# A change to a kernel

A Trainium2 kernel in raw Bass. Each change is traced through the code before it is run; then its result is given, and at the end why.

## The inputs

From the reference program:

~~~python
kernel_name = 'mk_macaron_d2_jaxref_r8_ed6a13'
~~~

The reference program's inputs, by name, type and shape:

~~~text
L0_attn_x: float32 [4, 256, 256]
L0_attn_Wq: float32 [2048, 256]
L0_attn_Wk: float32 [512, 256]
L0_attn_Wv: float32 [512, 256]
L0_attn_Wo: float32 [256, 2048]
L0_ffn_w_gate_up: float32 [2048, 256]
L0_ffn_w_down: float32 [256, 1024]
L1_attn_W_qkv: float32 [768, 256]
L1_attn_W_o: float32 [256, 256]
L1_ffn_gate_w: float32 [8, 256]
L1_ffn_w_gate: float32 [8, 256, 176]
L1_ffn_w_up: float32 [8, 256, 176]
L1_ffn_w_down: float32 [8, 176, 256]
L1_ffn_sw_gate: float32 [256, 704]
L1_ffn_sw_up: float32 [256, 704]
L1_ffn_sw_down: float32 [704, 256]
L1_ffn_shared_gate_w: float32 [256, 1]
~~~

## The kernel

This version passes the check below. Parts that the changes do not touch are left out, as marked.

~~~python
import math
from contextlib import ExitStack
import concourse.bass as bass
from concourse import mybir
P = 128
D = 256
KD = D // P
NB = 4
S = 256
TOK = NB * S
TT = TOK // P
HALF = TOK // 2
TPH = HALF // P
UPH = 2
# ... lines 15 to 36 left out
SC1 = DH1 ** -0.5
VC1 = DH1 + 1
NG1 = H1
BLK1 = 3
EPS = 1e-5
SX = 2.0 ** 6
SW = 2.0 ** 10
SH = 2.0 ** 5
SQ = 2.0 ** 4
SP = 2.0 ** 10
A_N, B_N, C_N, D_N = GLU + D, 4 * D, GLU, D
F32, F16, BF16, I32 = mybir.dt.float32, mybir.dt.float16, mybir.dt.bfloat16, mybir.dt.int32
# ... lines 49 to 59 left out
def macaron(nc, x_in, wa_in, wb_in, wc_in, wd_in, wg_in, rope0_in, rope1_in, mask_in, idf_in,
# ... lines 61 to 63 left out
    with ctx:
        def sb(name, shape, dt):
            return ctx.enter_context(nc.sbuf_tensor(name, shape, dt))
        def sem(name):
            return ctx.enter_context(nc.semaphore(name))
# ... lines 69 to 76 left out
        WE16 = WE[:, 0:G_N * E].bitcast(F16).rearrange("p (e k s n) -> p e k s n", e=E, k=2, s=2)
        WN = WB[:, D_N * 9:D_N * 9 + N_N * (E + 1)]
        WN16 = WN[0:KH, 0:N_N * E].bitcast(F16).rearrange("p (e k s n) -> p e k s n", e=E, k=2, s=2)
        WD16 = WB[:, 0:D_N * 8].bitcast(F16).rearrange("p (c s n) -> p c s n", c=8, s=2)
        WGR = sb("WGR", [P, KD, 16], F32)
        WGS = sb("WGS", [P, 2, KD, 16], F16)
        X = sb("X", [P, TT, D], F32)
        XT = sb("XT", [P, 2, KD, TOK], F16)
# ... lines 85 to 92 left out
        NK0 = 2 * KV0 * HALF
        KVR = sb("KVR", [P, NK0 + 2 * TT * KV0 * P], F16)
        KT0 = KVR[:, 0:NK0].rearrange("p (s g t) -> p s g t", s=2, g=KV0)
# ... lines 96 to 102 stand in the diff
        QT0 = ARENA[:, 2560:3584].bitcast(F16).rearrange("p (a s n) -> p a s n", a=2, s=2)
# ... lines 104 to 110 stand in the diff
        RE = ROUT[:, 576:832].rearrange("p (a t n) -> p a t n", a=4, t=TPH)
        EQ = ROUT[:, 832:896].rearrange("p (k t e) -> p k t e", k=2, t=TPH)
        EX = ROUT[:, 896:960].rearrange("p (k t e) -> p k t e", k=2, t=TPH)
# ... lines 114 to 123 left out
        MSK = sb("MSK", [P, TT, E], F16)
# ... lines 125 to 136 left out
        MB1 = sb("MB1", [P, 2, 4], BF16)
# ... lines 138 to 149 left out
        MASK = sb("MASK", [P, P], BF16)
        IDH = sb("IDH", [P, P], F16)
        IDB = sb("IDB", [P, P], BF16)
        IDF = sb("IDF", [P, P], F32)
        ZERO = sb("ZERO", [P, P], F16)
        SWT = sb("SWT", [P, 1], F32)
        LNSP = sb("LNSP", [P, 1], F32)
# ... lines 157 to 160 left out
        PS = ctx.enter_context(nc.psum_tensor("PS", [P, 8, 512], F32))
# ... lines 162 to 182 left out
        idx_done, table_done, x_part = sem("idx_done"), sem("table_done"), sem("x_part")
# ... lines 184 to 198 left out
        pv_done, ot_hi, ot_lo, proj_done = sem("pv_done"), sem("ot_hi"), sem("ot_lo"), sem("proj_done")
        kz_zero, ones_set = sem("kz_zero"), sem("ones_set")
        qk1_in, v1_in, v1_hi, v1_lo = sem("qk1_in"), sem("v1_in"), sem("v1_hi"), sem("v1_lo")
# ... lines 202 to 208 stand in the diff
            if not isinstance(count, int) or count > 0:
                eng.wait_ge(semaphore, count)
        TILES = [JF, JF, JS, JS]
        STEPS = [0, 2 * JF, 4 * JF, 4 * JF + 2 * JS, 4 * JF + 4 * JS]
        GLU_TURN, GLU_OF = [0, 2, 3, 6], [0, 2, 3, 5]
        Y_SCALE = [0.5 / (SH * SW), 1.0 / (SQ * SW), 0.5 / (SH * SW), 0.5 / (SH * SW), 1.0 / (SQ * SW),
# ... lines 215 to 218 left out
        def turn_count(n, u):
            return UPH * TURNS.index((n, u // UPH)) + u % UPH
        def norm_count(n, u):
            return UPH * NORMS.index((n, u // UPH)) + u % UPH
        def steps_before(f, hf):
            return STEPS[f] + hf * TILES[f]
        def y_ready(eng, phase, u):
            hf = u // UPH
# ... lines 227 to 229 left out
            elif phase == 1:
                eng.wait_ge(proj_done, NS0 * hf + NS0 - 1 + u % UPH)
# ... lines 232 to 234 left out
            return f >= 2 and isinstance(j, int) and j == JS - 1
        def rows(f, j):
            return slice(0, P // 2 if last_tile(f, j) else P)
# ... lines 238 to 244 stand in the diff
            return j, WA[:, ds((j + 1) * A_N, A_N)], WA16[:, j, 0, :], WA16[:, j, 1, :], 1
        def split_b(j):
# ... lines 247 to 298 left out
        def run_glu(eng, f, hf, step, side, parts=(0, 99)):
# ... lines 300 to 309 left out
            with eng.Fori(1, pairs) as pair:
# ... lines 311 to 318 left out
        def lagged(i, x, k, n):
            if isinstance(i, int) and not 0 <= 4 * i + x - k < 4 * n:
                return None
            return (i - 1 if x < k else i), (x - k) % 4
        P0, P1 = H0 // 2, H1 // 4
# ... lines 324 to 326 left out
        def odd_bank(hf):
            return 2 * (1 - hf)
# ... lines 329 to 336 stand in the diff
            return 2 * hf + i if i < 2 else 4 + i
        @block.sync
        def _(sp):
# ... lines 340 to 358 left out
            for table in XS:
                t3 = table.rearrange("(a p) d -> p a d", p=P)
                sp.dma_start(t3[:, :, 0:D + 1], ROUT[:, 0:D + 1].rearrange("p (o n) -> p o n", o=1)
                             .broadcast_to([P, ROWS // P, D + 1])).then_inc(dma_z, 16)
# ... lines 363 to 392 left out
        def _(pool):
            pl = nc.gpsimd
            pl.memset(ZERO[:, :], 0.0).then_inc(zeroed, 1)
            pl.memset(ONES[:, :], 1.0).then_inc(zeroed, 1)
            pl.memset(NHALF[:, :], -0.5).then_inc(zeroed, 1)
            pl.memset(LNSP[:, :], math.log(SP)).then_inc(zeroed, 1)
            pl.memset(SWT[:, :], SW).then_inc(zeroed, 1)
            pool.wait_ge(zeroed, 5)
            def turn(n, hf, units=range(UPH)):
                for u in (UPH * hf + i for i in units):
                    c = norm_count(n, u)
                    pool.wait_ge(bn_done, 2 * c + 2)
                    pl.tensor_scalar(RSTD[:, u, 0, :], MV[:, u, :, 1], SX ** -2, EPS * SX ** -2,
                                     ALU.mult, ALU.add).then_inc(var_scaled, 1)
                    pool.wait_ge(var_scaled, c + 1)
                    pl.tensor_tensor(RSTD[:, u, 1, :], RSTD[:, u, 0, :], NHALF[:, :],
                                     ALU.pow).then_inc(rstd_done, 1)
            def split(c, raw, hi, lo, back):
# ... lines 411 to 415 left out
                pl.tensor_tensor(r, r, by.broadcast_to(list(r.shape)), ALU.mult).then_inc(w_scaled, 1)
                pool.wait_ge(w_scaled, c + 1)
                pl.tensor_tensor(share(lo, 1), r, share(hi, 1), ALU.subtract).then_inc(w_lo_pool, 1)
            def glu_step(f, hf, j, a):
# ... lines 420 to 422 left out
                if low_on_pool(f, hf, j):
                    pool.wait_ge(hid_hi, st + 1)
                    r = rows(f, j)
                    pl.tensor_tensor(HH[r, a, 1, :], T3[r, :], HH[r, a, 0, :], ALU.subtract).then_inc(hid_lo, 1)
# ... lines 427 to 432 left out
            def scatter(n, hf, tiles=range(TPH)):
                m = ROUTED.index((n, hf)) // 2
                pool.wait_ge(dma_z, 64)
                pool.wait_ge(idx_done, ROUTED.index((n, hf)) + 1)
                for t in (TPH * hf + i for i in tiles):
                    for k in range(2):
                        pl.indirect_dma_start(XS[m], bass.IndirectOffsetOnAxis(ap=IDX[:, k, t:t + 1], axis=0),
                                              XN[:, t // 2, t % 2, :], None,
                                              bounds_check=ROWS - 1).then_inc(scattered[hf], 16)
# ... lines 442 to 447 left out
            def prepare1(i):
# ... lines 449 to 454 left out
                pl.memset(k6[rows, heads, i % 2, :], 0.0).then_inc(kz_zero, 1)
                pool.wait_ge(kz_zero, i + 1)
                if i == 3:
                    pool.wait_ge(down_done, STEPS[2])
                    pl.memset(VB1[:, 0, :, :, DH1:], 1.0).then_inc(ones_set, 1)
                    pool.wait_ge(ones_set, 1)
                    pl.memset(VB1[:, 1, :, :, DH1:], 0.0).then_inc(ones_set, 1)
                    pool.wait_ge(ones_set, 2)
            def rope_sine(r, a):
                pool.wait_ge(rope_swap, 2 * r + 2)
                t2 = T2[:, a, :].rearrange("p (b t) -> p b t", b=2)
                pl.tensor_tensor(t2, t2, ROPE0[:, 1:2, :].broadcast_to([P, 2, S]), ALU.mult).then_inc(rope_sin, 1)
            def rope_add(r, a):
                pool.wait_ge(rope_cos, r + 1)
                pool.wait_ge(rope_sin, r + 1)
                pl.tensor_tensor(T1[:, a, :], T1[:, a, :], T2[:, a, :], ALU.add).then_inc(rope_sum, 1)
            def step0(hf, p, x):
                st, r = NS0 * hf + 4 * p + x, RU * hf + KV0 + 2 * p
                more, before = not (isinstance(p, int) and p == P0 - 1), not (isinstance(p, int) and p == 0)
# ... lines 474 to 480 left out
                pl.tensor_tensor(pr, pr, rs.broadcast_to([P, 2, S]), ALU.mult).then_inc(norm_done, 1)
                if x % 2 and more:
                    rope_sine(r + 2 + x // 2, x // 2)
            def attention0(hf, n, th):
                for i in range(KV0 + 2):
                    rope_sine(RU * hf + i, i % 2)
                    rope_add(RU * hf + i, i % 2)
                    if i == (4 if hf else 2):
                        turn(n, th)
                for x in range(4):
                    step0(hf, 0, x)
                with pool.Fori(1, P0 - 1) as p:
# ... lines 493 to 496 left out
            def rotated1(t, a):
                pool.wait_ge(rope1_mul, 3 * t + 3)
                pl.tensor_tensor(T1[:, a, :], T1[:, a, :], T2[:, a, :], ALU.add).then_inc(rope1_sum, 1)
            def qk1_low(t, a):
# ... lines 501 to 503 left out
                k4 = QK1[:, a, H1:, :].rearrange("p h (s c n) -> p h s c n", c=2, s=2)
                pl.tensor_tensor(q4[:, :, :, 1, :], t4[:, 0:H1].broadcast_to([P, H1, 2, DH1]),
# ... lines 506 to 511 stand in the diff
            pl.memset(ROUT[:, 0:D + 1], 0.0).then_inc(rows_zero, 1)
            pl.iota(IOT[:, :], [[1, 32]], base=0, channel_multiplier=0).then_inc(iota_done, 1)
            pl.iota(IDP[:, :], [[2 * P, ROWS // P + TT]], base=0, channel_multiplier=2).then_inc(iota_done, 1)
# ... lines 515 to 522 left out
            scatter(3, 1)
# ... lines 524 to 528 left out
                if i % 6 == 5:
                    prepare1(i // 6)
            turn(4, 0)
# ... lines 532 to 544 stand in the diff
                results(1, b)
        @block.scalar
        def _(act):
            sc = nc.scalar
            act.dma_start(IDF[:, :], idf_in).then_inc(dma_id, 16)
            act.dma_start(WGR[:, :, :], wg_in).then_inc(dma_wg, 16)
            act.dma_start(T3[:, 0:P], mask_in).then_inc(dma_mask, 16)
            def split(c, raw, hi, lo, back):
                after(act, w_lo, c - back + 1)
                after(act, w_lo_pool, c - back + 1)
                sc.activation(hi, raw, ACT.Copy, scale=SW).then_inc(w_hi, 1)
            def turn_high(n, hf):
                for u in range(UPH * hf, UPH * hf + UPH):
                    act.wait_ge(turned, turn_count(n, u) + 1)
                    sc.activation(XT[:, 0, :, u * S:(u + 1) * S],
                                  PS[:, turn_bank(n, u), :].rearrange("p (k t) -> p k t", k=KD),
                                  ACT.Copy).then_inc(turned_hi, 1)
            def routing(n, hf):
                m = ROUTED.index((n, hf))
                act.wait_ge(route_diff, m + 1)
                sc.activation(RE[:, 1, :, 0:E], RE[:, 0, :, 0:E], ACT.Exp).then_inc(route_act, 1)
                sc.activation(RE[:, 1, :, E:GATES], RL[:, :, E:GATES], ACT.Tanh, scale=0.5).then_inc(route_act, 1)
            def glu_step(f, hf, j, a):
# ... lines 568 to 579 left out
                sc.activation(T1[r, 0, :], PS[r, GATE[a], :], ACT.Tanh, scale=0.5 / (SX * SW)).then_inc(tanh_done, 1)
                if last_tile(f, j):
                    sc.activation(T1[r, 1, :], PS[P // 2:, GATE[a], :], ACT.Copy).then_inc(up_done, 1)
# ... lines 583 to 586 left out
                sc.activation(HH[r, a, 0, :], T3[r, :], ACT.Copy).then_inc(hid_hi, 1)
# ... lines 588 to 593 left out
            def rope_swapped(r, bank, a):
# ... lines 595 to 597 left out
                sc.activation(T2[lo, a, :], PS[hi, bank, :], ACT.Copy).then_inc(rope_swap, 1)
                sc.activation(T2[hi, a, :], PS[lo, bank, :], ACT.Copy).then_inc(rope_swap, 1)
            def rope_high(r, a, hi):
                act.wait_ge(rope_sum, r + 1)
                sc.activation(hi, T1[:, a, :], ACT.Copy).then_inc(rope_hi, 1)
            def step0(hf, p, x):
                st, r = NS0 * hf + 4 * p + x, RU * hf + KV0 + 2 * p
                more, before = not (isinstance(p, int) and p >= P0 - 1), not (isinstance(p, int) and p in (0, P0))
                if lagged(p, x, 2, P0):
                    act.wait_ge(pt_done, st - 1)
                    after(act, pv_done, st - 3)
                    bank = odd_bank(hf) + 1 if x % 2 else 6
                    sc.activation(PT0[:, x % 2, 0, :], PS[:, bank, :], ACT.Copy, scale=SP).then_inc(pt_hi, 1)
                if lagged(p, x, 0, P0):
                    act.wait_ge(shift_done, st + 1)
                    bank = odd_bank(hf) if x % 2 else 5
                    for qt in range(2):
                        sc.activation(PR0[:, x % 2, qt * S:(qt + 1) * S], PS[:, bank, qt * S:(qt + 1) * S],
                                      ACT.Exp, bias=ST[:, x % 2, 1, qt:qt + 1], scale=SC0 / SQ ** 2,
                                      accum_out=ST[:, x % 2, 2, qt:qt + 1]).then_inc(exp_done, 1)
                if lagged(p, x, 3, P0):
                    act.wait_ge(pv_done, st - 2)
                    sc.activation(OT0[:, 1 - x % 2, 0, :], PS[:, OB, 0:S], ACT.Copy, scale=1 / SP).then_inc(ot_hi, 1)
# ... lines 621 to 628 left out
            def attention0(hf, n, th):
                r = RU * hf
                def value_high(i):
                    t = TPH * hf + i
                    act.wait_ge(v_in, t + 1)
                    sc.activation(V0[:, 0, t, :], PS[:, value_bank(hf, i), :], ACT.Copy,
                                  scale=SQ / (SX * SW)).then_inc(v_hi, 1)
# ... lines 636 to 662 left out
            def values1_high(hf, i, t):
                act.wait_ge(v1_in, t + 1)
                sc.activation(VB1[:, 0, t, :, 0:DH1], PS[:, v_bank(hf, i), 0:D].rearrange("p (h n) -> p h n", n=DH1),
                              ACT.Copy, scale=SQ / (SX * SW)).then_inc(v1_hi, 1)
            def qk1_high(hf, t, a):
# ... lines 668 to 673 left out
                sc.activation(q4[:, :, :, 0, :], t4[:, 0:H1].broadcast_to([P, H1, 2, DH1]),
                              ACT.Copy).then_inc(qk1_hi, 1)
                sc.activation(k4[:, :, 0, :, :], t4[:, H1:].broadcast_to([P, H1, 2, DH1]),
                              ACT.Copy).then_inc(qk1_hi, 1)
            def copies1(hf, i, t):
# ... lines 679 to 681 left out
                sc.activation(QT1[:, :, ds(i * P, P)], q, ACT.Copy).then_inc(q1_copied, 1)
                act.wait_ge(k1_copied, t + 1)
                sc.activation(KZ1.rearrange("p (h e) t -> p h e t", e=2)[P // 2:, :, 1, ds(i * P, P)], k,
                              ACT.Copy).then_inc(q1_copied, 1)
            def expert_blocks(m):
                def tokens_high(b):
# ... lines 688 to 690 left out
                    sc.activation(XTB[:, g % 2, 0], PS[:, TXB, 0:2 * P].rearrange("p (k t) -> p k t", k=KD),
                                  ACT.Copy).then_inc(xtb_hi, 1)
                def gate_tanh(b):
# ... lines 694 to 696 left out
                    sc.activation(T1[:, g % 2, 0:I_EXP], PS[:, GUB[g % 2], 0:I_EXP], ACT.Tanh,
                                  scale=0.5 / (SX * SW)).then_inc(gu_tanh, 1)
                def result(b):
# ... lines 700 to 702 left out
                    sc.activation(YB[:, g % 3, :], PS[:, YBK[g % 2], 0:D], ACT.Copy,
                                  scale=0.5 / (SH * SW)).then_inc(ye_copied, 1)
                def hidden_high(b):
                    g = NBK * m + b
                    act.wait_ge(he_turned, g + 1)
                    after(act, ye_done, g - 1)
                    sc.activation(HTB[:, g % 2, 0], PS[0:KH, THB, 0:2 * P].rearrange("p (k t) -> p k t", k=2),
                                  ACT.Copy).then_inc(htb_hi, 1)
                tokens_high(0)
                tokens_high(1)
                for i in range(NBK + 2):
# ... lines 714 to 719 left out
                    if i + 2 < NBK:
                        tokens_high(i + 2)
                    if m == 0 and 2 <= i < 18 and i % 2 == 0:
# ... lines 723 to 750 stand in the diff
                    qk1_high(1, TPH + i, i % 2)
                act.wait_ge(kz_zero, 4)
# ... lines 753 to 765 left out
                turn_high(6, 0)
# ... lines 767 to 772 left out
            sc.activation(LNSP2[:, :], LNSP[:, :], ACT.Tanh).then_inc(table, 1)
# ... lines 774 to 777 left out
            sc.activation(WGS[:, 0, :, :], WGR[:, :, :], ACT.Copy, scale=SW).then_inc(wg_hi, 1)
# ... lines 779 to 802 left out
        def _(dve):
            v = nc.vector
            def split(c, raw, hi, lo, back):
                dve.wait_ge(w_hi, c + 1)
                v.scalar_tensor_tensor(share(lo, 0), share(raw, 0), SW, share(hi, 0), ALU.mult,
                                       ALU.subtract).then_inc(w_lo, 1)
# ... lines 809 to 840 left out
            def turn_variance(n, u):
# ... lines 842 to 844 left out
                else:
                    dve.wait_ge(dma_x[u // UPH], 16)
# ... lines 847 to 855 left out
            def turn_norm(n, hf, units=range(UPH)):
                if n == 4:
                    dve.wait_ge(scattered[hf], 16 * 2 * TPH)
                for u in (UPH * hf + i for i in units):
                    dve.wait_ge(rstd_done, norm_count(n, u) + 1)
                    for t in range(2):
                        v.tensor_scalar(XN[:, u, t, 0:D], X[:, 2 * u + t, :], MV[:, u, t, 0:1],
                                        RSTD[:, u, 1, t:t + 1], ALU.subtract, ALU.mult).then_inc(xn_done, 1)
            def turn_low(n, hf):
                for u in range(UPH * hf, UPH * hf + UPH):
                    dve.wait_ge(turned_hi, turn_count(n, u) + 1)
                    v.tensor_tensor(XT[:, 1, :, u * S:(u + 1) * S],
                                    PS[:, turn_bank(n, u), :].rearrange("p (k t) -> p k t", k=KD),
                                    XT[:, 0, :, u * S:(u + 1) * S], ALU.subtract).then_inc(turned_lo, 1)
# ... lines 870 to 947 left out
            def glu_step(f, hf, j, a):
# ... lines 949 to 959 left out
                scale = 0.5 * SH / (SX * SW) ** 2
# ... lines 961 to 998 left out
            def expert_blocks(m):
# ... lines 1000 to 1014 left out
                def hidden_low(b):
                    g = NBK * m + b
                    dve.wait_ge(htb_hi, g + 1)
                    v.tensor_tensor(HTB[:, g % 2, 1], PS[0:KH, THB, 0:2 * P].rearrange("p (k t) -> p k t", k=2),
                                    HTB[:, g % 2, 0], ALU.subtract).then_inc(htb_lo, 1)
# ... lines 1020 to 1037 left out
            def rope_cosine(r, bank, a):
                dve.wait_ge(rope_swap, 2 * r + 2)
                after(dve, rope_lo, r - 1)
                v.tensor_tensor(T1[:, a, :].rearrange("p (b t) -> p b t", b=2),
                                PS[:, bank, :].rearrange("p (b t) -> p b t", b=2),
                                ROPE0[:, 0:1, :].broadcast_to([P, 2, S]), ALU.mult).then_inc(rope_cos, 1)
            def rope_low(r, a, lo, hi):
                dve.wait_ge(rope_hi, r + 1)
                v.tensor_tensor(lo, T1[:, a, :], hi, ALU.subtract).then_inc(rope_lo, 1)
            def step0(hf, p, x):
                st, r = NS0 * hf + 4 * p + x, RU * hf + KV0 + 2 * p
                more, before = not (isinstance(p, int) and p >= P0 - 1), not (isinstance(p, int) and p in (0, P0))
                if lagged(p, x, 0, P0):
                    dve.wait_ge(scores, st + 1)
                    bank = odd_bank(hf) if x % 2 else 5
# ... lines 1053 to 1065 left out
                if lagged(p, x, 2, P0):
                    dve.wait_ge(pt_hi, st - 1)
                    bank = odd_bank(hf) + 1 if x % 2 else 6
                    v.scalar_tensor_tensor(PT0[:, x % 2, 1, :], PS[:, bank, :], SP, PT0[:, x % 2, 0, :], ALU.mult,
                                           ALU.subtract).then_inc(pt_lo, 1)
# ... lines 1071 to 1073 left out
                if lagged(p, x, 3, P0):
                    dve.wait_ge(ot_hi, st - 2)
                    v.scalar_tensor_tensor(OT0[:, 1 - x % 2, 1, :], PS[:, OB, 0:S], 1 / SP, OT0[:, 1 - x % 2, 0, :],
                                           ALU.mult, ALU.subtract).then_inc(ot_lo, 1)
            def attention0(hf, n, th):
                r = RU * hf
                def value_low(i):
                    t = TPH * hf + i
                    dve.wait_ge(v_hi, t + 1)
                    v.scalar_tensor_tensor(V0[:, 1, t, :], PS[:, value_bank(hf, i), :], SQ / (SX * SW),
                                           V0[:, 0, t, :], ALU.mult, ALU.subtract).then_inc(v_lo, 1)
# ... lines 1085 to 1118 left out
            def rotate1(hf, i, t):
# ... lines 1120 to 1124 left out
                v.tensor_tensor(T1[:, a, :].rearrange("p (h n) -> p h n", n=DH1), ps.rearrange("p (h n) -> p h n", n=DH1),
                                ROPE1[:, i % 2:i % 2 + 1, 0, :].broadcast_to([P, 2 * H1, DH1]),
                                ALU.mult).then_inc(rope1_mul, 1)
                for e in range(2):
                    v.tensor_tensor(t2[:, :, :, e], p2[:, :, :, 1 - e],
                                    sn[:, :, :, e].broadcast_to([P, 2 * H1, DH1 // 2]),
                                    ALU.mult).then_inc(rope1_mul, 1)
            def values1_low(hf, i, t):
                dve.wait_ge(v1_hi, t + 1)
                v.scalar_tensor_tensor(VB1[:, 1, t, :, 0:DH1],
                                       PS[:, v_bank(hf, i), 0:D].rearrange("p (h n) -> p h n", n=DH1),
                                       SQ / (SX * SW), VB1[:, 0, t, :, 0:DH1], ALU.mult,
                                       ALU.subtract).then_inc(v1_lo, 1)
            def copies1(hf, i, t):
                dve.wait_ge(qk1_turned, t + 1)
                k = PS[0:P // 2, TURN1B + 1, :].bitcast(F16).rearrange("p (h t) -> p h t", t=P)
                v.tensor_copy(KZ1.rearrange("p (h e) t -> p h e t", e=2)[0:P // 2, :, 0, ds(i * P, P)],
                              k).then_inc(k1_copied, 1)
            def step1(hf, p, q):
                g = NG1 * hf + 4 * p + q
# ... lines 1145 to 1170 stand in the diff
            def attention1():
                def half(hf):
                    for p in range(2):
                        for q in range(4):
                            step1(hf, p, q)
                            if (hf, p) == (0, 0) and q < 2:
                                turn_stats(4, 1, (q,))
                            if hf == 0 and p and q in (1, 3):
                                turn_norm(4, 1, (q // 2,))
                            if hf and (p, q) == (0, 0):
# ... lines 1181 to 1193 stand in the diff
                dve.wait_ge(kz_zero, 4)
                for i in range(TPH):
                    after(dve, qk1_lo, 2 * i - 2)
# ... lines 1197 to 1203 left out
                turn_low(5, 0)
# ... lines 1205 to 1222 left out
            v.tensor_copy(IDH[:, :], IDF[:, :]).then_inc(narrowed, 1)
            v.tensor_copy(IDB[:, :], IDF[:, :]).then_inc(narrowed, 1)
# ... lines 1225 to 1228 left out
            v.tensor_copy(MASK[:, :], T3[:, 0:P]).then_inc(narrowed, 1)
# ... lines 1230 to 1233 left out
            v.scalar_tensor_tensor(WGS[:, 1, :, :], WGR[:, :, :], SW, WGS[:, 0, :, :], ALU.mult,
                                   ALU.subtract).then_inc(wg_lo, 1)
# ... lines 1236 to 1269 left out
        def _(pe):
            te = nc.tensor
            def product(dst, left, right, first=True, last=True):
                for n, (a, b) in enumerate(PASSES):
                    ins = te.matmul(dst, left(a), right(b), start=first and n == 0, stop=last and n == 2,
                                    skip_group_check=True)
                return ins
            def turn(n, hf):
                for u in range(UPH * hf, UPH * hf + UPH):
                    if n == 5:
                        pe.wait_ge(o1_done, NG1 * (hf + 1))
                    else:
                        pe.wait_ge(xn_done, 2 * norm_count(n, u) + 2)
                    for t in range(2):
                        for k in range(KD):
                            src = O1S[:, 2 * u + t, k * P:(k + 1) * P] if n == 5 else XN[:, u, t, k * P:(k + 1) * P]
                            ins = te.transpose(PS[:, turn_bank(n, u), k * S + t * P:k * S + (t + 1) * P], src, IDF[:, :])
                    ins.then_inc(turned, 1)
# ... lines 1288 to 1290 left out
            def route_logits(n, hf):
                pe.wait_ge(turned_lo, turn_count(n, UPH * hf + 1) + 1)
# ... lines 1293 to 1300 left out
            def prefix(n, hf):
# ... lines 1302 to 1305 left out
                te.matmul(out8[:, 0:TPH * E], LOW[:, :], mine.rearrange("p t e -> p (t e)"), start=True, stop=False,
                          skip_group_check=True)
# ... lines 1308 to 1431 left out
            def step0(hf, p, x):
                st, r = NS0 * hf + 4 * p + x, RU * hf + KV0 + 2 * p
                a = x % 2
                if lagged(p, x, 0, P0):
# ... lines 1436 to 1439 left out
                    bank = odd_bank(hf) if a else 5
                    for qt in range(2):
# ... lines 1442 to 1444 left out
                        if qt == 0:
                            te.matmul(PS[:, bank, P:S], IDB[:, :], MASK[:, :], start=False, stop=True,
                                      skip_group_check=True)
                    ins.then_inc(scores, 1)
                if lagged(p, x, 2, P0):
                    pe.wait_ge(norm_done, st - 1)
                    after(pe, pt_lo, st - 3)
                    bank = odd_bank(hf) + 1 if a else 6
# ... lines 1453 to 1475 left out
            def attention0(hf, n, th):
# ... lines 1477 to 1485 left out
                pe.wait_ge(turned_lo, turn_count(1, UPH * hf + 1) + 1)
# ... lines 1487 to 1508 left out
                for x in range(4):
                    if x == 1:
                        pe.wait_ge(turned_lo, turn_count(n, UPH * th + 1) + 1)
# ... lines 1512 to 1519 left out
            def queries_keys1(hf, i, t):
                for k in range(KD):
                    ins = product(PS[:, QK1B + i % 2, :].rearrange("p (c n) -> p c n", c=2),
# ... lines 1523 to 1525 left out
            def values1(hf, i, t):
                for k in range(KD):
                    ins = product(PS[:, v_bank(hf, i), 0:D], lambda s: XT[:, s, k, ds(t * P, P)],
                                  lambda s: WD16[:, 3 * k + 2, s, :], k == 0, k == KD - 1)
                ins.then_inc(v1_in, 1)
            def turn_qk(hf, t, a):
                pe.wait_ge(qk1_lo, 2 * t + 2)
                for x in range(H1):
                    src = QK1[:, a, :, :].rearrange("p h n -> p (h n)")[:, x * P:(x + 1) * P]
                    dst = PS[:, TURN1B + x // (H1 // 2), :].bitcast(F16)
# ... lines 1536 to 1596 stand in the diff
                    with pe.Fori(1, P1 - 1) as p:
                        for q in range(4):
# ... lines 1599 to 1607 stand in the diff
                        pe.wait_ge(turned_lo, turn_count(5, u) + 1)
                        for t in range(2):
                            for k in range(KD):
                                ins = product(y_tiles(u)[:, t, :],
# ... lines 1612 to 1624 left out
                for i in range(TPH):
                    after(pe, q1_copied, 2 * i)
# ... lines 1627 to 1630 left out
                        pe.wait_ge(v1_lo, i + 1)
                        values1(0, i + 2, i + 2)
                pe.wait_ge(q1_copied, 2 * TPH)
# ... lines 1634 to 1640 stand in the diff
                values1(1, 1, TPH + 1)
                output(0)
                turn_tile(0)
# ... lines 1644 to 1650 left out
                turn(6, 0)
                turn_tile(2)
                route_logits(6, 0)
# ... lines 1654 to 1660 stand in the diff
            def left_down(f, hf):
                return lambda: None, lambda: last_down(f, hf)
            def last_steps0():
# ... lines 1664 to 1666 left out
            def keep_busy(n):
                for _ in range(n):
                    te.matmul(PS[:, GATE[0], :], ZERO[:, :], ONES[:, :],
# ... lines 1670 to 1673 left out
            turn(0, 0)
# ... lines 1675 to 1724 left out
def _tables(np):
    f = np.float32
    scale = f(SQ / (SX * SW))
# ... lines 1728 to 1761 left out
~~~

## The check

Each version is built for the chip and then run in the instruction-level simulator with its race detector on. The run must end, and the outputs must be finite and agree with the reference within bounds. A version can fail by a data race, a semaphore race, a deadlock, NaN or inf, wrong values, a read of memory that it has not written, or a refusal by the build. The simulator fills memory that was never written with NaN and refuses most reads of bytes that still belong to an earlier tile. The race detector takes semaphore waits and drains, with what follows from them, as order. Queue order serves between TensorE's matmuls and transposes, except in the row-tile case below; on another engine it does not order a compute instruction's write after an earlier compute instruction's read, whatever the distance. It also counts as data races, when nothing orders them, two engines on one PSUM bank and 32-partition quadrant, reads included; two matmuls from different row tiles of one tiling mode into one bank and quadrant; and two Pool instructions in which different Q7 cores both read or both write the same 16 partitions, the cores being counted from each operand's start partition. A wait on an engine's compute instruction covers its earlier compute instructions. Most reads of SBUF or PSUM bytes last written under another tensor's name are refused, padding included.

## Change 1, to the kernel above

~~~diff
--- before.py
+++ after.py
@@ -96,7 +96,7 @@
         V0 = KVR[:, NK0:].rearrange("p (s t n) -> p s t n", s=2, t=TT)
         KZ1 = KVR[:, 0:H1 * HALF].rearrange("p (h t) -> p h t", h=H1)
         QT1 = KVR[:, H1 * HALF:].rearrange("p (h t) -> p h t", t=HALF)
-        ARENA = sb("ARENA", [P, 3584], F32)
+        ARENA = sb("ARENA", [P, 4608], F32)
         PR0 = ARENA[:, 0:1024].rearrange("p (a n) -> p a n", a=2)
         PT0 = ARENA[:, 1024:2048].bitcast(F16).rearrange("p (a s n) -> p a s n", a=2, s=2)
         OT0 = ARENA[:, 2048:2560].bitcast(F16).rearrange("p (a s n) -> p a s n", a=2, s=2)
@@ -104,7 +104,7 @@
         HH = ARENA[:, 0:1024].bitcast(F16).rearrange("p (a s n) -> p a s n", a=2, s=2)
         QK1 = ARENA[:, 0:2048].bitcast(F16).rearrange("p (a h n) -> p a h n", a=2, h=2 * H1)
         PR1 = ARENA[:, 0:1536].rearrange("p (a n) -> p a n", a=2)
-        PT1 = ARENA[:, 1536:3072].bitcast(F16).rearrange("p (a s n) -> p a s n", a=2, s=2)
+        PT1 = ARENA[:, 1536:4608].bitcast(F16).rearrange("p (a s n) -> p a s n", a=4, s=2)
         ROUT = sb("ROUT", [P, 1536], F32)
         RC = ROUT[:, 0:512].rearrange("p (a t e f) -> p a t e f", a=2, t=TPH, e=E)
         RL = ROUT[:, 512:576].rearrange("p (t n) -> p t n", t=TPH)
@@ -202,7 +202,7 @@
         rope1_mul, rope1_sum, qk1_hi, qk1_lo = (sem(n) for n in ("rope1_mul", "rope1_sum", "qk1_hi", "qk1_lo"))
         qk1_turned, q1_copied, k1_copied = sem("qk1_turned"), sem("q1_copied"), sem("k1_copied")
         scores1, shift1_done, shifted1 = (sem(n) for n in ("scores1", "shift1_done", "shifted1"))
-        exp1_done, pt1_done, pt1_hi, pt1_lo = (sem(n) for n in ("exp1_done", "pt1_done", "pt1_hi", "pt1_lo"))
+        exp1_done, pt1_hi, pt1_lo = (sem(n) for n in ("exp1_done", "pt1_hi", "pt1_lo"))
         pv1_done, recip1_done, o1_done, proj1_done = (sem(n) for n in ("pv1_done", "recip1_done", "o1_done", "proj1_done"))
         block = ctx.enter_context(nc.Block())
         def after(eng, semaphore, count):
@@ -238,7 +238,7 @@
         def weights(f):
             return WA16 if f < 2 else WC16
         def turn_bank(n, u):
-            return u - UPH if n == 4 and u >= UPH else u
+            return u
         def y_tiles(u):
             return PS[:, u, :].rearrange("p (t n) -> p t n", t=2)
         def split_a(j):
@@ -329,8 +329,8 @@
         QK1B, TURN1B = 4, 6
         def v_bank(hf, i):
             return 2 * hf + i % 2
-        def pt1_part(a, s, i):
-            return PT1[:, a, s, i * BLK1 * P:(i + 1) * BLK1 * P]
+        def exp_bank(a):
+            return 4 + 2 * a
         def up_bank(f, a):
             return UP + a
         def value_bank(hf, i):
@@ -506,6 +506,21 @@
                                  q4[:, :, :, 0, :], ALU.subtract).then_inc(qk1_lo, 1)
                 pl.tensor_tensor(k4[:, :, 1, :, :], t4[:, H1:].broadcast_to([P, H1, 2, DH1]),
                                  k4[:, :, 0, :, :], ALU.subtract).then_inc(qk1_lo, 1)
+            def step1(hf, p, q):
+                g = NG1 * hf + 4 * p + q
+                pool.wait_ge(exp1_done, g + 1)
+                pl.tensor_tensor(PT1[:, q, 1, :], PR1[:, q % 2, :], PT1[:, q, 0, :], ALU.subtract).then_inc(pt1_lo, 1)
+            def half1(hf):
+                for p in range(2):
+                    for q in range(4):
+                        step1(hf, p, q)
+                        if (hf, p) == (0, 0) and q < 2:
+                            turn(4, 1, (q,))
+                        if hf and p * 4 + q in (3, 5, 7):
+                            scatter(6, 0, ((p * 4 + q) // 2 - 1,))
+                with pool.Fori(2, P1) as p:
+                    for q in range(4):
+                        step1(hf, p, q)
             turn(0, 0)
             split(*split_a(0))
             split(*split_a(1))
@@ -532,13 +547,14 @@
             for i in range(TPH):
                 rotated1(i, i % 2)
                 qk1_low(i, i % 2)
-            turn(4, 1)
+            half1(0)
             for i in range(TPH):
                 rotated1(TPH + i, i % 2)
                 qk1_low(TPH + i, i % 2)
                 if i == 1:
                     turn(6, 0)
-            scatter(6, 0)
+            half1(1)
+            scatter(6, 0, (3,))
             run_glu(pool, 3, 0, glu_step, glu_side)
             scatter(6, 1)
             for b in range(NBK):
@@ -723,28 +739,25 @@
                         split(*split_d(i // 2 - 1))
             def step1(hf, p, q):
                 g = NG1 * hf + 4 * p + q
-                if lagged(p, q, 2, P1):
-                    after(act, pv1_done, g - 3)
-                    for i in range(2):
-                        act.wait_ge(pt1_done, 2 * g - 3 + i)
-                        sc.activation(pt1_part(q % 2, 0, i), PS[:, 6 + i, 0:BLK1 * P], ACT.Copy).then_inc(pt1_hi, 1)
-                if lagged(p, q, 0, P1):
-                    act.wait_ge(shifted1, g + 1)
-                    bank = 4 if q % 2 else 2 * hf
-                    sc.activation(PR1[:, q % 2, :].rearrange("p (b n) -> p b n", b=2),
-                                  PS[:, bank:bank + 2, 0:384], ACT.Exp, bias=LNSP[:, :],
-                                  scale=SC1 / SQ ** 2).then_inc(exp1_done, 1)
+                act.wait_ge(shifted1, g + 1)
+                bank = exp_bank(q % 2)
+                after(act, pv1_done, g - 3)
+                sc.activation(PT1[:, q, 0, :].rearrange("p (b n) -> p b n", b=2), PS[:, bank:bank + 2, 0:384], ACT.Exp,
+                              bias=LNSP[:, :], scale=SC1 / SQ ** 2).then_inc(pt1_hi, 1)
+                after(act, pt1_lo, g - 1)
+                sc.activation(PR1[:, q % 2, :].rearrange("p (b n) -> p b n", b=2), PS[:, bank:bank + 2, 0:384], ACT.Exp,
+                              bias=LNSP[:, :], scale=SC1 / SQ ** 2).then_inc(exp1_done, 1)
             def attention1():
                 def half(hf):
                     for q in range(4):
                         step1(hf, 0, q)
-                    with act.Fori(1, P1) as p:
+                    with act.Fori(1, P1 - 1) as p:
                         for q in range(4):
                             step1(hf, p, q)
-                    step1(hf, P1, 0)
-                    if hf == 0:
-                        turn_high(4, 1)
-                    step1(hf, P1, 1)
+                    for q in range(4):
+                        step1(hf, P1 - 1, q)
+                        if (hf, q) == (0, 1):
+                            turn_high(4, 1)
                     turn_high(5, hf)
                 def high(i):
                     values1_high(1, i, TPH + i)
@@ -1145,26 +1158,16 @@
                 a = q % 2
                 if lagged(p, q, 0, P1):
                     dve.wait_ge(scores1, g + 1)
-                    bank = 4 if a else 2 * hf
+                    bank = 2 * hf
                     for qt, cols in ((0, slice(0, P)), (1, slice(P, 3 * P))):
                         v.tensor_reduce(MB1[:, a, 2 * qt:2 * qt + 2], PS[:, bank:bank + 2, cols], AX.X, ALU.max,
                                         negate=True).then_inc(shift1_done, 1)
-                item, turned_item = lagged(p, q, 3, P1), lagged(p, q, 2, P1)
-                def low(i):
-                    dve.wait_ge(pt1_hi, 2 * g - 3 + i)
-                    v.tensor_tensor(pt1_part(a, 1, i), PS[:, 6 + i, 0:BLK1 * P], pt1_part(a, 0, i),
-                                    ALU.subtract).then_inc(pt1_lo, 1)
-                if turned_item:
-                    low(0)
-                if item:
+                if item := lagged(p, q, 3, P1):
                     b = 1 - a
-                    o = PS[:, odd_bank(hf) + b, 0:128].rearrange("p (t n) -> p t n", t=4)
+                    o = PS[:, 2 * hf + b, 384:512].rearrange("p (t n) -> p t n", t=4)
                     r1 = R1[:, b, :].rearrange("p (t n) -> p t n", n=1)
                     dve.wait_ge(pv1_done, g - 2)
                     v.reciprocal(r1, o[:, :, DH1:VC1]).then_inc(recip1_done, 1)
-                if turned_item:
-                    low(1)
-                if item:
                     dve.wait_ge(recip1_done, g - 2)
                     v.tensor_tensor(O1S[:, TPH * hf:TPH * hf + 4, ds((4 * item[0] + item[1]) * DH1, DH1)],
                                     o[:, :, 0:DH1], r1.broadcast_to([P, 4, DH1]), ALU.mult).then_inc(o1_done, 1)
@@ -1181,13 +1184,15 @@
                                 routing_slots(6, 0)
                             if hf and (p, q) == (1, 0):
                                 routing_weights(6, 0)
-                    with dve.Fori(2, P1) as p:
+                    with dve.Fori(2, P1 - 1) as p:
                         for q in range(4):
                             step1(hf, p, q)
+                    for q in range(4):
+                        step1(hf, P1 - 1, q)
+                        if (hf, q) == (0, 1):
+                            turn_low(4, 1)
                     for q in range(3):
                         step1(hf, P1, q)
-                        if (hf, q) == (0, 0):
-                            turn_low(4, 1)
                 def rotate(i):
                     dve.wait_ge(qk1_lo, 2 * (TPH + i) - 2)
                     rotate1(1, i, TPH + i)
@@ -1536,61 +1541,68 @@
                     y = x % (H1 // 2)
                     ins = te.transpose(dst[:, y * P:(y + 1) * P], src, IDH[:, :])
                 ins.then_inc(qk1_turned, 1)
+            def diagonal(bank):
+                return PS[:, bank, 0:BLK1 * P].rearrange("p (b n) -> p b n", b=BLK1)[:, 0:BLK1:2, :]
+            def twice(x):
+                return x.rearrange("p (o n) -> p o n", o=1).broadcast_to([P, 2, P])
             def scores_of(hf, p, q):
-                bank = 4 if q % 2 else 2 * hf
-                after(pe, exp1_done, NG1 * hf + 4 * p + q - 1)
                 for i in range(2):
+                    bank = 2 * hf + i
                     for qt, c0 in ((0, 0), (1, P)):
-                        te.matmul(PS[:, bank + i, c0:c0 + (qt + 1) * P],
+                        te.matmul(PS[:, bank, c0:c0 + (qt + 1) * P],
                                   QT1[:, 2 * p + q // 2, i * S + qt * P:i * S + (qt + 1) * P],
                                   KZ1[:, 4 * p + q, i * S:i * S + (qt + 1) * P], start=qt == 0, stop=False,
                                   skip_group_check=True)
-                        ins = te.matmul(PS[:, bank + i, 2 * c0:2 * c0 + P], IDB[:, :], MASK[:, :], start=False,
-                                        stop=False, skip_group_check=True)
+                    ins = te.matmul(diagonal(bank), IDB[:, :], twice(MASK[:, :]), start=False, stop=True,
+                                    skip_group_check=True)
                 ins.then_inc(scores1, 1)
+            def turned_scores(hf, p, q):
+                after(pe, exp1_done, NG1 * hf + 4 * p + q - 1)
+                for i in range(2):
+                    bank = exp_bank(q % 2) + i
+                    for kt in range(2):
+                        te.matmul(PS[:, bank, 2 * kt * P:2 * P + kt * P],
+                                  KZ1[:, 4 * p + q, i * S + kt * P:i * S + (kt + 1) * P],
+                                  QT1[:, 2 * p + q // 2, i * S + kt * P:(i + 1) * S], start=kt == 0, stop=False,
+                                  skip_group_check=True)
+                    te.matmul(diagonal(bank), MASK[:, :], twice(IDB[:, :]), start=False, stop=False,
+                              skip_group_check=True)
             def step1(hf, p, q):
                 g = NG1 * hf + 4 * p + q
                 a = q % 2
-                bank = 4 if a else 2 * hf
-                if lagged(p, q, 2, P1):
-                    pe.wait_ge(exp1_done, g - 1)
+                if lagged(p, q, 0, P1):
+                    pe.wait_ge(shift1_done, 2 * g + 2)
                     for i in range(2):
-                        after(pe, pt1_lo, 2 * g - 5 + i)
-                        for j in range(BLK1):
-                            ins = te.transpose(PS[:, 6 + i, j * P:(j + 1) * P],
-                                               PR1[:, a, (BLK1 * i + j) * P:(BLK1 * i + j + 1) * P], IDF[:, :])
-                        ins.then_inc(pt1_done, 1)
-                if item := lagged(p, q, 3, P1):
-                    h, b = 4 * item[0] + item[1], 1 - a
-                    pe.wait_ge(pt1_lo, 2 * g - 4)
+                        bank = exp_bank(a) + i
+                        for qt in range(2):
+                            shift = MB1[:, a, 2 * qt + i:2 * qt + i + 1].broadcast_to([P, P])
+                            ins = te.matmul(PS[:, bank, qt * P:(1 + 2 * qt) * P], shift,
+                                            twice(IDB[:, :]) if qt else IDB[:, :], start=False, stop=qt == 1,
+                                            skip_group_check=True)
+                    ins.then_inc(shifted1, 1)
+                ahead = (p, q + 1) if q < 3 else (p + 1, 0)
+                more = lagged(ahead[0], ahead[1], 0, P1)
+                if more:
+                    scores_of(hf, *ahead)
+                if item := lagged(p, q, 2, P1):
+                    h, b = 4 * item[0] + item[1], a
+                    pe.wait_ge(pt1_lo, g - 1)
                     for i in range(2):
                         for qt in range(2):
                             for kt in range(qt + 1):
                                 blk = BLK1 * i + qt + kt
-                                c0 = (2 * i + qt) * 32
-                                ins = product(PS[:, odd_bank(hf) + b, c0:c0 + VC1],
-                                              lambda s: PT1[:, b, s, blk * P:(blk + 1) * P],
+                                c0 = 384 + (2 * i + qt) * 32
+                                ins = product(PS[:, 2 * hf + b, c0:c0 + VC1],
+                                              lambda s: PT1[:, item[1], s, blk * P:(blk + 1) * P],
                                               lambda s: VB1[:, s, TPH * hf + 2 * i + kt, h, :], kt == 0, kt == qt)
                     ins.then_inc(pv1_done, 1)
-                if lagged(p, q, 0, P1):
-                    pe.wait_ge(shift1_done, 2 * g + 2)
-                    for i in range(2):
-                        for qt, c0 in ((0, 0), (1, P)):
-                            n = (qt + 1) * P
-                            ins = te.matmul(PS[:, bank + i, c0:c0 + n], IDB[:, :],
-                                            MB1[:, a, 2 * qt + i:2 * qt + i + 1].broadcast_to([P, n]),
-                                            start=False, stop=qt == 1, skip_group_check=True)
-                    ins.then_inc(shifted1, 1)
-                if q < 3 and lagged(p, q, 0, P1):
-                    scores_of(hf, p, q + 1)
-                elif q == 3 and lagged(p + 1, 0, 0, P1):
-                    scores_of(hf, p + 1, 0)
+                if more:
+                    turned_scores(hf, *ahead)
             def attention1():
                 def half(hf):
                     scores_of(hf, 0, 0)
+                    turned_scores(hf, 0, 0)
                     for q in range(4):
-                        if q == 3 and hf:
-                            pe.wait_ge(idx_done, 3)
                         step1(hf, 0, q)
                         if q == 0 and hf:
                             prefix(6, 0)
@@ -1599,9 +1611,9 @@
                             step1(hf, p, q)
                     for q in range(4):
                         step1(hf, P1 - 1, q)
+                        if (hf, q) == (0, 0):
+                            turn(4, 1)
                     step1(hf, P1, 0)
-                    if hf == 0:
-                        turn(4, 1)
                     step1(hf, P1, 1)
                 def output(hf):
                     for u in range(UPH * hf, UPH * hf + UPH):
@@ -1634,7 +1646,6 @@
                 half(0)
                 pe.wait_ge(turned_lo, turn_count(4, 3) + 1)
                 queries_keys1(1, 0, TPH)
-                step1(0, P1, 2)
                 queries_keys1(1, 1, TPH + 1)
                 turn(5, 0)
                 values1(1, 0, TPH)
@@ -1654,7 +1665,6 @@
                 turn_tile(3)
                 pe.wait_ge(q1_copied, 2 * TT)
                 half(1)
-                step1(1, P1, 2)
                 turn(5, 1)
                 output(1)
             nothing = (lambda: None, lambda: None)
~~~

### Trace

1. The hunks in order.
 - ARENA grows from 3584 to 4608 F32 columns. PT1 becomes columns 1536:4608, with four slots instead of two.
 - The semaphore `pt1_done` goes.
 - `turn_bank(n, u)` becomes `u`. `pt1_part` goes and `exp_bank(a)` = 4 + 2a comes.
 - Pool gains `step1`/`half1`, which compute PT1's low part. `turn(4, 1)` and the first three tiles of `scatter(6, 0)` are spread into `half1`; the last tile follows `half1(1)`.
 - Scalar `step1` now takes Exp twice from banks 4,5 or 6,7, into PT1 high and PR1.
 - Vector `step1` reduces from `bank = 2 * hf` always. It loses the low-part subtract and reads the attention result from `PS[:, 2 * hf + b, 384:512]`.
 - Tensor gets `diagonal`, `twice`, a new `scores_of`, `turned_scores`, and a `step1` that puts PV at columns 384 and up of bank `2 * hf + b`.
 - `turn(4, 1)` moves on four engines. `step1(.., P1, 2)` and `wait_ge(idx_done, 3)` go on PE.

2. Sizes. PT1 is 3072 F32 columns, so 6144 F16, which is 4 × 2 × 768. 768 is two banks of 384, matching `"p (b n) -> p b n", b=2`. PR1 is 1536 columns, 2 × 768. ARENA grows 4 KiB a partition; the total is in left-out lines. QK1 covers columns 0:2048 of ARENA, and its n is 64 if H1 = 16, which fits DH1 = 16, NG1 = 16 and P1 = 4. PV columns then end at 384 + 96 + 17 = 497, inside the 512 of the bank.

3. Is the transposed score arithmetic right? `turned_scores` writes kt=0 at columns 0:256 (key block 0, queries 0 and 1) and kt=1 at 256:384 (key block 1, query 1). The mask goes through `te.matmul(diagonal(bank), MASK, twice(IDB))`, that is MASK transposed, onto blocks 0 and 2, the two diagonals. The shift matmul has a broadcast MB1 column as stationary and the identity as moving, so column n receives MB1[n], the query's shift. qt=0 covers 0:128 and qt=1 covers 128:384. PV takes block 3i + qt + kt: (0,0)=0, (1,0)=1, (1,1)=2. The layout agrees.

4. Do the `start` flags damage partial sums? The scores of g+1 finish before PV starts in the same bank, and PV groups run one after another. By the Trainium skill's PSUM page a first matmul clears bits, not data, and finished scores are only read afterwards. In banks 4 to 7 only kt=0 of each bank starts. No sum is lost here.

5. Does the new chain ACT → Pool → PE close? ACT at g waits `shifted1` g+1, `pv1_done` g-3 and `pt1_lo` g-1. Pool at g waits `exp1_done` g+1. PE's PV of item g-2 waits `pt1_lo` g-1. PT1 slot q is reused four items later: PV(g-4) done is `pv1_done` = g-3. PR1 slot reuse needs Pool g-2, which is `pt1_lo` = g-1. `turned_scores(g+1)` waits `exp1_done` >= g, so item g-1 has left its exp bank. No cycle shows: PE step 2 waits `pt1_lo` 1, which comes from item 0.

6. `turn(4, 1)` on PE follows step g=12 and now writes banks 2 and 3. In half 0 the score banks are 0 and 1 and the exp banks 4 to 7, so 2 and 3 are free of attention work. ACT copies after its g=13 and DVE after its g=13, so none of the three waits on something queued behind itself. The removed `idx_done` wait guarded the older use of the odd banks, which half 1 no longer uses for PV.

7. Now bank `2 * hf + b`. Before, PV went to `odd_bank(hf) + b`, away from score banks. Now scores and PV share banks 0 and 1 in half 0. Is every PE write there ordered against DVE's reads? PE step g runs: wait `shift1_done` 2g+2; the shifts; `scores_of(g+1)`, which increments `scores1`; then wait `pt1_lo` g-1; then PV(g-2) into bank `2 * hf + g % 2`.

8. First trip with PV, half 0, g=2. `scores_of(3)` writes banks 0 and 1 and brings `scores1` to 4. PE then waits `pt1_lo` >= 1 and writes PV(0) into bank 0, columns 384 and up. DVE step 3 runs `dve.wait_ge(scores1, g + 1)`, that is 4, then `v.tensor_reduce(... PS[:, bank:bank + 2, cols] ...)` over banks 0 and 1. Its `pv1_done` wait (g-2 = 1) stands after the reduces. Does `pt1_lo` >= 1 bring in reduce 3? It comes from Pool item 0, after ACT item 0, after `shift1_done` 2: reduce 0 only. So PV(0) on PE and reduce(3) on DVE have no order either way, in the same bank and all quadrants.

9. Do disjoint columns (0:384 against 384:497) save it? The Trainium skill's PSUM page says that engines collide by bank and 32-partition quadrant, disjoint columns included, and reads returned wrong data in its measurements. The check counts exactly this as a data race.

10. A middle trip, g=6: PV(4) into bank 0 after `scores1` = 8; DVE reduce(7) waits for 8 alone. `pt1_lo` >= 5 reaches back only to `shift1_done` of item 4. The same hole repeats in every trip up to the last reduces.

11. A second place: DVE at step g, after its reduces, reads `o` of item g-3 from bank `2 * hf + b`, then multiplies from it. PE step g is released by `shift1_done` 2g+2, incremented by those reduces, and writes `scores_of(g+1)` into both score banks. PE has no wait on `recip1_done` or `o1_done` there. At g=3: the reciprocal of item 0 in bank 0 against `scores_of(4)` into bank 0, unordered again.

12. The build side: stationary and moving operands with broadcast or stepped patterns, SBUF sources on Pool, PSUM only on PE, ACT and DVE. Nothing printed is plainly refused, and new PT1 bytes are written by ACT and Pool before PE reads them.

13. Weighing: the arithmetic, slot reuse and progress hold on the printed lines. The shared score/PV banks leave PE writes and DVE reads unordered in steps 8 and 11, on every schedule as far as order by semaphores goes. The forecast is a data race reported as a PSUM bank conflict between TensorE and VectorE in bank 0, in the first attention trips of half 0.

Verdict before the run: it fails with a data race (chance of passing: 4 in 100).

### Result

The version failed with a data race.

~~~text
PsumBankConflict: PSUM bank conflict (core 0): DVE READ(PS) and the earlier PE WRITE(PS) both use PSUM bank 0, partitions 0-31, and nothing orders them: the earlier instruction is PE instruction #3525 and engine DVE is only synchronized with PE instructions through #3507.
Prior Instruction I-11356 :  PE Matmult out=[dt.float32@PS_set+480:[[4096, 128], [1, 17]]] in=[dt.float16@WA_set+816:[[18432, 128], [1, 17]], dt.float16@ARENA_set+4480:[[9216, 128], [1, 128]]] start_tensor_calc=False stop_tensor_calc=True tile_size=(128, 128) tile_position=(0, 0)  update:S[pv1_done]++1
Current Instruction I-5530 : DVE TensorReduce wait:S[scores1]>=4 out=[dt.bfloat16@MB1_set+4:[[8, 128], [1, 2]]] in=[dt.float32@PS_set:[[4096, 128], [512, 2], [1, 128]]] op=AluOpType.max axis=AxisListType.X negate=True  update:S[shift1_done]++1
~~~

## Trying a fix

Steps 8 and 11 found this. PE #3525 is PV(0), writing PS+480 in bank 0; I-5530 is reduce(3), waiting only `scores1` >= 4, and DVE is synchronized only through PE #3507. PE needs waits for the next reduce and for output reads, the drain trips included.

~~~diff
--- before.py
+++ after.py
@@ -1547,4 +1547,5 @@
                 return x.rearrange("p (o n) -> p o n", o=1).broadcast_to([P, 2, P])
             def scores_of(hf, p, q):
+                after(pe, o1_done, NG1 * hf + 4 * p + q - 3)
                 for i in range(2):
                     bank = 2 * hf + i
@@ -1587,4 +1588,7 @@
                 if item := lagged(p, q, 2, P1):
                     h, b = 4 * item[0] + item[1], a
+                    if more:
+                        pe.wait_ge(shift1_done, 2 * g + 4)
+                    after(pe, o1_done, g - 3)
                     pe.wait_ge(pt1_lo, g - 1)
                     for i in range(2):
~~~

PV(g-2) now follows reduce(g+1), and scores(g+1) follow the reads of item g-3. The wait g-3 also protects PV(14) and PV(15), after the last scores. DVE reduces before it waits for `pv1_done`, so the added waits close no printed cycle; `more` avoids waiting for absent reduces. The `turn(4, 1)` copies precede reduce(14) without needing PV(11). Risks are a hidden fault in left-out routing or bank users, but a pass is more likely. Chance of passing: 79 in 100.

The patched version passed the check.

The pass bears out the two orders, the next reduce before PV and the output reads before new writes; it was not run on a chip. The patch cures the fault and keeps the shared banks. It gives up the overlap of PV(g-2) with reduce(g+1). In middle trips the PV wait for `g - 3` is already covered by the wait for `g - 2` that `scores_of(g+1)` makes just before; it serves the drain. No run tested each wait alone.

## Why change 1 failed

The deciding rule stands in the check and in the Trainium skill's PSUM page: two engines conflict by bank and quadrant, whatever the columns.

Before the change the products went to `odd_bank(hf) + b`, away from the score banks. PE's wait on `pt1_lo`, then raised by DVE, also covered DVE's earlier output reads. Pool now raises it, so that cover went too.

A chip would be harmed if the accesses overlap (not run): the PSUM page reports an error and wrong read data.

The trace in hindsight. The forecast was right. Step 8 decided it, and the message has its pair.

Steps 8 and 11 hold. The conflict of step 11, the reciprocal of item 0 against `scores_of(4)`, is supported by the code but was not reported by a run. The patched version orders it with the wait on `o1_done` in `scores_of`.

The trace did not list a third place: at g=16 PV(14) reuses item 12's bank while PE has only `shift1_done` 32, given before DVE reads item 12. The same holds at g=17 for PV(15) and item 13. The patched version's `after(pe, o1_done, g - 3)` covers it.

Step 6 on the removed `idx_done` wait rested on left-out lines, as `prefix`'s bank is not printed. Step 2's total was left open; the run reached simulation.

To carry over. When a change moves a PSUM result into unused columns of a bank that another engine still uses, check order for the whole bank and quadrant: for each access of that engine, find the wait that puts it before the new write or after it.
